# A change to a kernel

A Trainium2 kernel in raw Bass. Each change is traced through the code before it is run; then its result is given, and at the end why.

## The inputs

From the reference program:

~~~python
kernel_name = 'mk_conv_seq_d4_conv_nchw512_r4_7381de'
~~~

The reference program's inputs, by name, type and shape:

~~~text
x: float32 [16, 128, 16, 16]
L0_conv_w1: float32 [16, 256]
L0_conv_b1: float32 [16]
L0_conv_w2: float32 [128, 16]
L0_conv_b2: float32 [128]
L1_conv_reduce_w: float32 [64, 128]
L1_conv_reduce_b: float32 [64]
L1_conv_dw_w: float32 [64, 1, 3, 3]
L1_conv_dw_b: float32 [64]
L1_conv_bn_gamma: float32 [64]
L1_conv_bn_beta: float32 [64]
L1_conv_bn_mean: float32 [64]
L1_conv_bn_var: float32 [64]
L1_conv_gate_w1: float32 [8, 64]
L1_conv_gate_b1: float32 [8]
L1_conv_gate_w2: float32 [64, 8]
L1_conv_gate_b2: float32 [64]
L1_conv_temperature: float32 [8, 1, 1]
L1_conv_post_w: float32 [128, 128]
L1_conv_post_b: float32 [128]
L2_conv_gamma: float32 [128]
L2_conv_beta: float32 [128]
L2_conv_w_qkv: float32 [384, 128]
L2_conv_b_qkv: float32 [384]
L2_conv_w_proj: float32 [128, 128]
L2_conv_b_proj: float32 [128]
L3_conv_Wq: float32 [128, 128, 3, 3]
L3_conv_Wk: float32 [128, 128, 3, 3]
L3_conv_Wv: float32 [128, 128, 3, 3]
L3_conv_Wc: float32 [128, 128, 3, 3]
L3_conv_gamma: float32 [128]
L3_conv_beta: float32 [128]
~~~

## The kernel

This version passes the check below. Parts that the changes do not touch are left out, as marked.

~~~python
from contextlib import ExitStack
import numpy as np
import concourse.bass as bass
from concourse import mybir
N, C, H, W = 16, 128, 16, 16
HW = H * W
PAIRS = N // 2
PX = 2 * HW
P = 128
CH = HW // P
HID0 = 2 * C // 16
MID = C // 2
HID1 = MID // 8
HEADS = 8
DH = C // HEADS
SLOT = 32
QUADS = HEADS * SLOT // P
TAPS = 9
PW = W + 2
GC = C // 32
GPX = P // N
BATCH = 4
BATCHES = HW // GPX // BATCH
L2_SCALE = DH ** -0.5
L3_SCALE = float(1.0 / np.sqrt(np.float32(C)))
FAR = -1e30
STAGE = {1: 0, 3: 1, 4: 2, 5: 3, 6: 4, 7: 5, 9: 6, 10: 7, 11: 8, 13: 9, 14: 10, 15: 11, 16: 12, 17: 13, 18: 14,
         20: 15, 21: 16}
STAGES = 17
SLOTS = 3 * HEADS
TAPS_IN = [0, 0, 0, 1, 2, 2, 2, 2, 3, 1, 1, 1, 1, 1, 1, 0, 3, 1, 1, 1, 1, 1, 1, 0]
CONV_OUT = {7: 0, 14: 1, 22: 2}
TAPS_END = (2, 1, 3, 2)
LAG = 2
OUT_SLOT = 2 * HEADS + LAG
F32 = mybir.dt.float32
F32R = mybir.dt.float32r
ALU = mybir.AluOpType
ACT = mybir.ActivationFunctionType
X = mybir.AxisListType.X
SMALL = [("ident", P), ("lo_rows", 1), ("hi_rows", 1), ("one_row", 1), ("sign_b", 1),
         ("w1x", HID0), ("w1o", HID0), ("w2", C), ("b1", 1), ("b2", 1),
         ("reduce_w", MID), ("reduce_b", 1), ("dw", TAPS), ("dw_b", 1), ("bn_gamma", 1), ("bn_beta", 1),
         ("bn_mean", 1), ("bn_var", 1), ("gb1", 1), ("gb2", 1), ("bq", QUADS), ("bv", 1), ("bproj", 1),
         ("wproj", C),
         ("gw1", 2 * HID1), ("gw2", P), ("fwd", CH * 2 * P), ("mask1", P), ("mask3", P), ("group", P),
         ("mean_all", P), ("inv_aa", HW), ("inv_bb", HW), ("inv_ab", HW), ("even_a", HW), ("even_b", HW),
# ... lines 48 to 54 left out
SMALL_W = _o
FIRST_W = AT["gw1"][0]
def program(nc, x, small, convs, out):
    with ExitStack() as ctx:
        def sb(name, shape, dt=F32):
            return ctx.enter_context(nc.sbuf_tensor(name, shape, dt))
        def sem(name):
            return ctx.enter_context(nc.semaphore(name))
        cst = sb("cst", [P, SMALL_W])
        def c(name, rows=P, r0=0):
            a, b = AT[name]
            return cst[r0:r0 + rows, a:b]
# ... lines 67 to 76 left out
        pow_half = sb("pow_half", [P, N])
# ... lines 78 to 84 left out
        o0 = sb("o0", [P, 2, HW])
        diff0 = sb("diff0", [P, 2, HW])
# ... lines 87 to 154 left out
        pads_1 = v_flat.rearrange("p (e m h w) -> p e m h w", e=2, m=2, w=PW)
        pad_hi = [pads[:, 0, :, :, :], pads_1[:, 0, :, :, :]]
        pad_lo = [pads[:, 1, :, :, :], pads_1[:, 1, :, :, :]]
        qkv3 = [sb(n, [P, N * HW]) for n in ("q3", "k3", "v3")]
        nmax3 = sb("nmax3", [P, 2, BATCH])
        att3_sum = sb("att3_sum", [P, 2, BATCH])
        att3_inv = sb("att3_inv", [P, BATCH])
        logit3 = [prob[:, n, :, :].rearrange("p k x -> p (k x)") for n in range(2)]
        att3 = [x1[:, :, :].rearrange("p m x -> p (m x)"), x2[:, :, :].rearrange("p m x -> p (m x)")]
        att3_n = [x_in[:, :, :].rearrange("p m x -> p (m x)"), xn[:, :, :].rearrange("p m x -> p (m x)")]
        att3_t = [o0[:, :, :].rearrange("p m x -> p (m x)"), diff0[:, :, :].rearrange("p m x -> p (m x)")]
        v3_t = nmax2[:, :, :, :, :].rearrange("p s k q c -> p s (k q) c")
        w3 = qk[:, :, :, :].rearrange("p s q x -> p (s q x)")
        w3_hi, w3_lo = w3[:, 0:TAPS * C], w3[:, TAPS * C:2 * TAPS * C]
        virt = qkv3[0]
        act3 = qkv3[1]
        y = qkv3[2]
        stats3 = sb("stats3", [P, N, 6])
        msq3 = sb("msq3", [P, N, 2])
        tm3 = sb("tm3", [P, N])
        tmv3 = sb("tmv3", [P, N, 2])
        var3 = sb("var3", [P, N])
        rstd3 = sb("rstd3", [P, N])
        la = sb("la", [P, N])
        lma = sb("lma", [P, N])
        lb = sb("lb", [P, N])
        bank = [ctx.enter_context(nc.psum_tensor(f"bank{n}", [P, 512], F32)) for n in range(8)]
        FRONT = (0, 1)
        S_BANK = 2
        ST_BANK = (3, 4)
        O_BANK = (5, 6)
        H_BANK = (S_BANK, FRONT[1])
        CONV = 7
        def s_bank(n):
            if n < HEADS:
                return O_BANK[n % 2]
            return O_BANK[1] if n < HEADS + HEADS // 2 + LAG and n % 2 else S_BANK
        def s_before(n):
            return max([k + 1 for k in range(n) if s_bank(k) == s_bank(n)], default=0)
# ... lines 194 to 216 left out
        st_done, st_exp, pv_done, den_done, h_scaled = sem("st_done"), sem("st_exp"), sem("pv_done"), sem("den_done"), sem("h_scaled")
        o2_copied, ot_done, x2_res_done = sem("o2_copied"), sem("ot_done"), sem("x2_res_done")
        ht_done, ht_copied, proj_done, x3_done = sem("ht_done"), sem("ht_copied"), sem("proj_done"), sem("x3_done")
        x3_kept = sem("x3_kept")
        pad_hi_done, pad_lo_done, conv_done, conv_copied = sem("pad_hi_done"), sem("pad_lo_done"), sem("conv_done"), sem("conv_copied")
        dot3_done, v3t_done, logit3_done, nmax3_done = sem("dot3_done"), sem("v3t_done"), sem("logit3_done"), sem("nmax3_done")
        att3_exp, att3_inv_done, att3_scaled, att3t_done = sem("att3_exp"), sem("att3_inv_done"), sem("att3_scaled"), sem("att3t_done")
        att3t_copied, v3t_copied, virt_done, virt_copied = sem("att3t_copied"), sem("v3t_copied"), sem("virt_done"), sem("virt_copied")
        ln_chain, tot3_done, var3_done, rstd3_done, ln_ready = sem("ln_chain"), sem("tot3_done"), sem("var3_done"), sem("rstd3_done"), sem("ln_ready")
        act3_done, last_hi, last_lo, last_conv = sem("act3_done"), sem("last_hi"), sem("last_lo"), sem("last_conv")
        y_done, y_stored = sem("y_done"), sem("y_stored")
        def tiled(t):
            return t[:, :].rearrange("p (t n x) -> p n t x", n=N, x=GPX)
        def halves(t):
            return t[:, :, :].rearrange("p m (e k) -> p m e k", e=2)
        def after(eng, s, value):
            if not (isinstance(value, int) and value <= 0):
                eng.wait_ge(s, value)
        x_d = x.rearrange("n c h w -> c n (h w)")
        out_d = out.rearrange("n c h w -> c n (h w)")
        block = ctx.enter_context(nc.Block())
        @block.sync
        def _(sp):
            sp.dma_start(x_in[:, :, :], x_d[:, 0:2, :]).then_inc(x_loaded, 16)
            sp.dma_start(cst[:, 0:FIRST_W], small[:, 0:FIRST_W]).then_inc(cst_loaded, 16)
            sp.dma_start(cst[:, FIRST_W:], small[:, FIRST_W:]).then_inc(cst2_loaded, 16)
            def load_weights(k):
                if k:
                    sp.wait_ge(w_split, k)
                sp.dma_start(w_stage[:, :], convs[:, k * TAPS * C:(k + 1) * TAPS * C]).then_inc(wst_loaded, 16)
            def load_x(i):
                sp.wait_ge(xt_done, i)
                sp.wait_ge(o0_done, i)
                sp.wait_ge(sum_x_done, i)
                sp.wait_ge(diff0_done, i)
                sp.dma_start(x_in[:, :, :], x_d[:, bass.ds(2 * i, 2), :]).then_inc(x_loaded, 16)
            load_weights(0)
            load_weights(1)
            load_x(1)
            load_weights(2)
            load_weights(3)
            with sp.Fori(2, PAIRS) as i:
                load_x(i)
            with sp.Fori(0, PAIRS) as i:
                sp.wait_ge(y_done, i + 1)
                sp.dma_start(out_d[:, bass.ds(2 * i, 2), :], y[:, bass.ds(i * PX, PX)]
                             .rearrange("p (m x) -> p m x", m=2)).then_inc(y_stored, 16)
            sp.wait_ge(y_stored, 16 * PAIRS)
        @block.gpsimd
        def _(pool):
            pool.memset(pow_half[:, :], -0.5).then_inc(pool_set, 1)
            pool.memset(red[:, :, :], 0.0).then_inc(pool_set, 1)
            pool.memset(pads[:, :, :, :, :].bitcast(F32), 0.0).then_inc(pool_set, 1)
# ... lines 270 to 272 left out
            pool.wait_ge(pool_set, 1)
            pool.tensor_tensor(bn_tmp[:, 1:2], bn_tmp[:, 0:1], pow_half[:, 0:1], ALU.pow).then_inc(bn_pow, 1)
            def split_weights(k, hi, lo):
                pool.wait_ge(wst_loaded, 16 * (k + 1))
                pool.tensor_copy(hi, w_stage[:, :]).then_inc(w_split_hi, 1)
                pool.wait_ge(w_split_hi, k + 1)
                pool.tensor_tensor(lo, w_stage[:, :], hi.bitcast(F32), ALU.subtract).then_inc(w_split, 1)
            def parts(k):
                return [t[:, k, :, :].rearrange("p t c -> p (t c)") for t in (w_hi, w_lo)]
            def stage(k, i):
                if k == 3:
                    pool.wait_ge(o0_scaled, 2 * i + 2)
                    pool.wait_ge(x_loaded, 16 * i + 16)
                    pool.tensor_tensor(diff0[:, :, :], x_in[:, :, :], o0[:, :, :], ALU.subtract).then_inc(diff0_done, 1)
                if k == 8:
                    pool.wait_ge(n2m_done, i + 1)
                    pool.tensor_tensor(rn[:, :], n2m[:, :], pow_half[:, 0:1], ALU.pow).then_inc(rn_done, 1)
                if k == 11:
                    pool.wait_ge(ab_copied, i + 1)
# ... lines 292 to 295 left out
                if k == 16:
                    pool.wait_ge(gvar_done, i + 1)
                    pool.tensor_tensor(grstd[:, :], gvar[:, :], pow_half[:, 0:2], ALU.pow).then_inc(grstd_done, 1)
            def residual(i):
                pool.wait_ge(x2_done, 2 * i + 2)
                after(pool, x3_done, 2 * i)
                pool.tensor_tensor(x2_res[:, :, :].rearrange("p m x -> p (m x)"),
                                   x2[:, :, :].rearrange("p m x -> p (m x)"),
                                   proj_bias[:, :].to_broadcast([P, PX]), ALU.add).then_inc(x2_res_done, 1)
            def keep(j):
                pool.wait_ge(pad_hi_done, 2 * j + 2)
                pool.tensor_copy(x3[:, bass.ds(j * PX, PX)],
                                 x3_pair[:, :, :].rearrange("p m x -> p (m x)")).then_inc(x3_kept, 1)
            def prob_low(j, n):
                pool.wait_ge(st_exp, 2 * HEADS * j + n + 1)
                if n >= 3:
                    pool.wait_ge(pv_done, 2 * HEADS * j + n - 2)
                pool.tensor_tensor(p_lo[:, n % 3, :, :], prob[:, n % 2, :, :], p_hi[:, n % 3, :, :].bitcast(F32),
                                   ALU.subtract).then_inc(p_split, 1)
            def slots(j, i=None, cj=None):
                before = not (isinstance(j, int) and j == 0)
                residual(j)
                for s in range(SLOTS):
                    if s == 3 and before:
                        keep(j - 1)
                    if s in (0, 4) and cj is None:
                        split_weights(1 + s // 4, *parts(1 + s // 4))
                    if s >= HEADS:
                        prob_low(j, s - HEADS)
                    if s in STAGE and i is not None:
                        stage(STAGE[s], i)
# ... lines 327 to 333 left out
            pool.wait_ge(vec_set, 6)
            slots(0, 1)
            with pool.Fori(2, PAIRS) as i:
                slots(i - 1, i, i - 2)
            slots(PAIRS - 1, None, PAIRS - 2)
            keep(PAIRS - 1)
            pool.wait_ge(pv_done, 2 * HEADS * PAIRS)
            pool.memset(v_flat.bitcast(F32), 0.0).then_inc(pool_set, 1)
            split_weights(3, w3_hi, w3_lo)
            pool.wait_ge(var3_done, 1)
            pool.tensor_tensor(rstd3[:, :], var3[:, :], pow_half[:, :], ALU.pow).then_inc(rstd3_done, 1)
        @block.scalar
        def _(act):
            def conv_copy(i, w):
                act.wait_ge(conv_done, 3 * i + w + 1)
                act.activation(tiled(qkv3[w])[:, bass.ds(2 * i, 2), :, :],
                               bank[CONV][:, :].rearrange("p (m t x) -> p m t x", m=2, x=GPX),
                               ACT.Copy).then_inc(conv_copied, 1)
            def stage(k, i):
                if k == 1:
# ... lines 354 to 357 left out
                if k == 2:
                    act.wait_ge(att0t_done, i + 1)
                    act.activation(att0_t[:, :, :], bank[0][:, 0:2 * C], ACT.Copy).then_inc(att0t_copied, 1)
                if k == 3:
                    act.wait_ge(o0_done, i + 1)
# ... lines 363 to 378 left out
                if k == 8:
                    act.wait_ge(dw_tap, TAPS * i + TAPS)
                    act.activation(xr[:, :], even[:, :], ACT.Relu, bias=bn_shift[:, :],
                                   scale=bn_scale[:, :], accum_out=sum_xr[:, :]).then_inc(xr_done, 1)
# ... lines 383 to 391 left out
                if k == 11:
                    act.wait_ge(dft_done, i + 1)
                    act.activation(ab[:, :, :], bank[0][:, 0:2 * P], ACT.Copy).then_inc(ab_copied, 1)
                if k == 12:
                    act.wait_ge(even_done, i + 1)
                    act.activation(even[:, :], bank[0][:, 0:HW], ACT.Copy).then_inc(even_copied, 1)
                    act.wait_ge(nmax1_done, i + 1)
                    act.activation(att1[:, :], logit1[:, :], ACT.Exp, bias=nmax1[:, :],
# ... lines 400 to 404 left out
            def o2_copy(j, m, half):
                act.wait_ge(pv_done, 2 * HEADS * j + HEADS * m + HEADS // 2 * (half + 1))
                after(act, ot_done, 2 * j + m)
                act.activation(o2[:, QUADS * half:QUADS * (half + 1), :].rearrange("p q x -> p (q x)"),
                               bank[O_BANK[half]][:, :], ACT.Copy).then_inc(o2_copied, 1)
            def h_copy(j, m):
                act.wait_ge(ht_done, 2 * j + m + 1)
                act.activation(h_c[:, m, :], bank[H_BANK[m]][:, 0:HW], ACT.Copy).then_inc(ht_copied, 1)
            def qk_high_parts(i, what):
                for q in range(QUADS):
# ... lines 415 to 422 left out
            def slots(j, i=None, cj=None):
                for s in range(SLOTS):
                    n = s - HEADS
                    if s == 1 and not (isinstance(j, int) and j == 0):
                        h_copy(j - 1, 1)
                    if n >= 0:
                        scores = bank[ST_BANK[n % 2]][:, :]
                        act.wait_ge(st_done, 2 * HEADS * j + n + 1)
                        if n >= 3:
                            act.wait_ge(pv_done, 2 * HEADS * j + n - 2)
                        act.activation(p_hi[:, n % 3, :, :], scores, ACT.Exp, scale=L2_SCALE)
                        if n >= 2:
                            act.wait_ge(p_split, 2 * HEADS * j + n - 1)
                        act.activation(prob[:, n % 2, :, :], scores, ACT.Exp, scale=L2_SCALE).then_inc(st_exp, 1)
                    if n == HEADS // 2 + LAG - 1 or n == HEADS + HEADS // 2 + LAG - 1:
                        o2_copy(j, n // HEADS, 0)
                    if n == HEADS + LAG - 1:
                        o2_copy(j, 0, 1)
                    if s == OUT_SLOT + 1:
                        h_copy(j, 0)
                    if s in CONV_OUT and cj is not None and not (i is None and CONV_OUT[s] == 2):
                        conv_copy(cj, CONV_OUT[s])
                    if s in STAGE and i is not None:
                        stage(STAGE[s], i)
                if i is not None:
                    qk_high_parts(i, "q")
                o2_copy(j, 1, 1)
                if i is not None:
                    qk_high_parts(i, "k")
# ... lines 452 to 458 left out
            slots(0, 1)
            with act.Fori(2, PAIRS) as i:
                slots(i - 1, i, i - 2)
            slots(PAIRS - 1, None, PAIRS - 2)
            h_copy(PAIRS - 1, 1)
            conv_copy(PAIRS - 2, 2)
            for w in range(3):
                conv_copy(PAIRS - 1, w)
            for b in range(BATCHES + 1):
                if b < BATCHES:
                    act.wait_ge(nmax3_done, b + 1)
                    if b >= 2:
                        act.wait_ge(att3_scaled, b - 1)
                    for g in range(BATCH):
                        act.activation(att3[b % 2][:, g * P:(g + 1) * P], logit3[b % 2][:, g * P:(g + 1) * P], ACT.Exp,
                                       bias=nmax3[:, b % 2, g:g + 1],
                                       accum_out=att3_sum[:, b % 2, g:g + 1]).then_inc(att3_exp, 1)
                    act.wait_ge(v3t_done, b + 1)
                    if b >= 2:
                        act.wait_ge(virt_done, b - 1)
                    act.activation(v3_t[:, b % 2, :, :], bank[2 + b % 2][:, :], ACT.Copy).then_inc(v3t_copied, 1)
                if b >= 1:
                    act.wait_ge(att3t_done, b)
                    act.activation(att3_t[(b - 1) % 2], bank[4 + (b - 1) % 2][:, :], ACT.Copy).then_inc(att3t_copied, 1)
            act.wait_ge(ln_ready, 1)
            with act.Fori(0, N) as n:
                act.activation(act3[:, bass.ds(n * HW, HW)].rearrange("p (t x) -> p t x", x=GPX),
                               tiled(virt)[:, bass.ds(n, 1), :, :], ACT.Relu, bias=lb[:, bass.ds(n, 1)],
                               scale=la[:, bass.ds(n, 1)]).then_inc(act3_done, 1)
        @block.vector
        def _(dve):
            dve.memset(ones_r[:, :].bitcast(F32), 1.0).then_inc(vec_set, 1)
            dve.wait_ge(cst_loaded, 16)
            dve.tensor_scalar(bn_tmp[:, 0:1], c("bn_var"), 1e-5, None, ALU.add).then_inc(vec_pre, 1)
            dve.tensor_scalar(neg_b2[:, :], c("b2"), -1.0, None, ALU.mult).then_inc(vec_set, 1)
            dve.tensor_scalar(neg_gb2[:, :], c("gb2"), -1.0, None, ALU.mult).then_inc(vec_set, 1)
            dve.tensor_scalar(bq_lo[:, :], c("bq"), c("lo_rows"), None, ALU.mult).then_inc(vec_set, 1)
            dve.tensor_tensor(bn_shift[:, :], c("dw_b"), c("bn_mean"), ALU.subtract).then_inc(vec_pre, 1)
            dve.wait_ge(bn_pow, 1)
            dve.tensor_tensor(bn_scale[:, :], bn_tmp[:, 1:2], c("bn_gamma"), ALU.mult).then_inc(vec_pre, 1)
            dve.wait_ge(vec_pre, 3)
            dve.scalar_tensor_tensor(bn_shift[:, :], bn_shift[:, :], bn_scale[:, :], c("bn_beta"),
                                     ALU.mult, ALU.add).then_inc(vec_set, 1)
            dve.wait_ge(bias_mm, 1)
            dve.tensor_tensor(proj_bias[:, :], bank[CONV][:, 0:1], c("bproj"), ALU.add).then_inc(vec_set, 1)
            dve.wait_ge(vec_set, 6)
            dve.wait_ge(pool_set, 7)
            def stage(k, i):
# ... lines 507 to 509 left out
                if k == 1:
# ... lines 511 to 513 left out
                    dve.wait_ge(att0_exp, 2 * i + 2)
                    dve.reciprocal(att0_inv[:, :], att0_sum[:, :]).then_inc(att0_inv_done, 1)
                if k == 2:
                    dve.wait_ge(x_loaded, 16 * i + 16)
                    dve.tensor_reduce(sum_x[:, :], x_in[:, :, :], X, ALU.add).then_inc(sum_x_done, 1)
                if k == 5:
                    dve.wait_ge(z0_exp, i + 1)
                    dve.tensor_scalar(z0p[:, :], z0[:, :], 1.0, None, ALU.add).then_inc(z0_chain, 1)
                    dve.wait_ge(z0_chain, 2 * i + 1)
                    dve.reciprocal(se[:, :], z0p[:, :]).then_inc(z0_chain, 1)
                    dve.wait_ge(z0_chain, 2 * i + 2)
                    dve.wait_ge(diff0_done, i + 1)
                    for m in range(2):
                        dve.scalar_tensor_tensor(x1[:, m, :], diff0[:, m, :], se[:, m:m + 1], o0[:, m, :],
                                                 ALU.mult, ALU.add).then_inc(x1_done, 1)
                if k in (6, 7, 8):
                    dve.wait_ge(red_copied, i + 1)
                    for t in range(3 * (k - 6), 3 * (k - 5)):
# ... lines 532 to 535 left out
                        else:
                            dve.wait_ge(dw_tap, TAPS * i + t)
                            dve.scalar_tensor_tensor(dwa, tap, wt, dwa, ALU.mult,
                                                     ALU.add).then_inc(dw_tap, 1)
                if k == 8:
                    dve.wait_ge(n2_done, i + 1)
# ... lines 542 to 644 left out
            def normalise(j, m):
                out_h = bank[S_BANK][:, :].rearrange("p (n w) -> p n w", w=SLOT)
                dve.wait_ge(ot_done, 2 * j + m + 1)
                dve.reciprocal(den2[:, :, :].rearrange("p k h -> p (k h)"), out_h[:, :, DH]).then_inc(den_done, 1)
                dve.wait_ge(den_done, 2 * j + m + 1)
                dve.tensor_tensor(h_t[:, :, :].rearrange("p k (h d) -> p (k h) d", d=DH), out_h[:, :, 0:DH],
                                  den2[:, :, :].rearrange("p k h -> p (k h)").unsqueeze(2)
                                  .to_broadcast([P, CH * HEADS, DH]), ALU.mult).then_inc(h_scaled, 1)
            def add_x2(j, m):
                dve.wait_ge(proj_done, 2 * j + m + 1)
                dve.wait_ge(x2_res_done, j + 1)
                after(dve, x3_kept, j)
                dve.tensor_tensor(x3_pair[:, m, :], bank[H_BANK[m]][:, HW:2 * HW], x2_res[:, m, :],
                                  ALU.add).then_inc(x3_done, 1)
            def pad(j, m):
                after(dve, conv_done, 3 * j)
                dve.wait_ge(x3_done, 2 * j + m + 1)
                x3_m = x3_pair[:, m, :].rearrange("p (h w) -> p h w", w=W)
                hi, lo = [t[0][:, m, 1:H + 1, 1:W + 1] for t in (pad_hi, pad_lo)]
                dve.tensor_copy(hi, x3_m).then_inc(pad_hi_done, 1)
                dve.wait_ge(pad_hi_done, 2 * j + m + 1)
                dve.tensor_tensor(lo, x3_m, hi.bitcast(F32), ALU.subtract).then_inc(pad_lo_done, 1)
            def slots(j, i=None):
                for s in range(SLOTS):
                    if s in (HEADS, 2 * HEADS):
                        join_max(j, s // HEADS - 1)
                    if s == 2 and not (isinstance(j, int) and j == 0):
                        add_x2(j - 1, 1)
                        pad(j - 1, 1)
                    if s < 2 * HEADS:
                        row_max(j, s)
                    if s == 3:
                        qk_low_parts(j, "k")
                    if s == 5:
                        values(j)
                    if s == OUT_SLOT:
                        normalise(j, 0)
                    if s == OUT_SLOT + 2:
                        add_x2(j, 0)
                    if s in STAGE and i is not None:
                        stage(STAGE[s], i)
                if i is not None:
                    qk_low_parts(i, "q")
                    pad(j, 0)
                normalise(j, 1)
# ... lines 690 to 694 left out
                slots(i - 1, i)
            slots(PAIRS - 1)
            add_x2(PAIRS - 1, 1)
            pad(PAIRS - 1, 0)
            pad(PAIRS - 1, 1)
            mask = c("mask3").unsqueeze(1).to_broadcast([P, BATCH, P])
            for b in range(BATCHES + 2):
                if b < BATCHES:
                    dve.wait_ge(dot3_done, b + 1)
                    if b >= 2:
                        dve.wait_ge(att3_exp, BATCH * (b - 1))
                    logits = logit3[b % 2].rearrange("p (g x) -> p g x", g=BATCH)
                    dve.scalar_tensor_tensor(logits, bank[b % 2][:, :].rearrange("p (g x) -> p g x", g=BATCH),
                                             L3_SCALE, mask, ALU.mult, ALU.add).then_inc(logit3_done, 1)
                    dve.wait_ge(logit3_done, b + 1)
                    dve.tensor_reduce(nmax3[:, b % 2, :], logits, X, ALU.max, negate=True).then_inc(nmax3_done, 1)
                a = b - 1
                if 0 <= a < BATCHES:
                    dve.wait_ge(att3_exp, BATCH * (a + 1))
                    after(dve, att3_scaled, a)
                    dve.reciprocal(att3_inv[:, :], att3_sum[:, a % 2, :]).then_inc(att3_inv_done, 1)
                    dve.wait_ge(att3_inv_done, a + 1)
                    if a >= 2:
                        dve.wait_ge(att3t_done, a - 1)
                    dve.tensor_tensor(att3_n[a % 2].rearrange("p (g x) -> p g x", g=BATCH),
                                      att3[a % 2].rearrange("p (g x) -> p g x", g=BATCH),
                                      att3_inv[:, :].unsqueeze(2).to_broadcast([P, BATCH, P]),
                                      ALU.mult).then_inc(att3_scaled, 1)
                a = b - 2
                if a >= 0:
                    dve.wait_ge(virt_done, a + 1)
                    dve.tensor_copy(virt[:, a * BATCH * P:(a + 1) * BATCH * P], bank[6 + a % 2][:, :]).then_inc(virt_copied, 1)
            dve.wait_ge(virt_copied, BATCHES)
            for n in range(N):
                dve.bn_stats(stats3[:, n, :], tiled(virt)[:, n, :, :]).then_inc(ln_chain, 1)
            k = N
            dve.wait_ge(ln_chain, k)
            dve.tensor_tensor(msq3[:, :, :], halves(stats3)[:, :, :, 1], halves(stats3)[:, :, :, 1],
                              ALU.mult).then_inc(ln_chain, 1)
            dve.wait_ge(ln_chain, k + 1)
            dve.scalar_tensor_tensor(halves(stats3)[:, :, :, 2], halves(stats3)[:, :, :, 2], 2.0 / HW,
                                     msq3[:, :, :], ALU.mult, ALU.add).then_inc(ln_chain, 1)
            dve.wait_ge(tot3_done, 1)
            dve.tensor_copy(tmv3[:, :, :].rearrange("p n k -> p (n k)"), bank[0][:, 0:2 * N]).then_inc(ln_chain, 1)
            dve.wait_ge(ln_chain, k + 3)
            dve.tensor_tensor(tm3[:, :], tmv3[:, :, 0], tmv3[:, :, 0], ALU.mult).then_inc(ln_chain, 1)
            dve.wait_ge(ln_chain, k + 4)
            dve.tensor_tensor(tm3[:, :], tmv3[:, :, 1], tm3[:, :], ALU.subtract).then_inc(ln_chain, 1)
            dve.wait_ge(ln_chain, k + 5)
            dve.tensor_scalar(var3[:, :], tm3[:, :], 1e-5, None, ALU.add).then_inc(var3_done, 1)
            dve.wait_ge(rstd3_done, 1)
            dve.tensor_scalar(la[:, :], rstd3[:, :], c("ln_gamma"), None, ALU.mult).then_inc(ln_chain, 1)
            dve.wait_ge(ln_chain, k + 6)
            dve.tensor_tensor(lma[:, :], tmv3[:, :, 0], la[:, :], ALU.mult).then_inc(ln_chain, 1)
            dve.wait_ge(ln_chain, k + 7)
            dve.tensor_scalar(lb[:, :], lma[:, :], -1.0, c("ln_beta"), ALU.mult, ALU.add).then_inc(ln_ready, 1)
            def split_act(i, s):
                dve.wait_ge(act3_done, 4 * i + 2 * s + 2)
                after(dve, last_conv, 2 * i + s - 1)
                r = act3[:, bass.ds((2 * i + s) * PX, PX)].rearrange("p (m h w) -> p m h w", m=2, w=W)
                for m in range(2):
                    dve.tensor_copy(pad_hi[s][:, m, 1:H + 1, 1:W + 1], r[:, m, :, :]).then_inc(last_hi, 1)
                dve.wait_ge(last_hi, 4 * i + 2 * s + 2)
                for m in range(2):
                    ins = dve.tensor_tensor(pad_lo[s][:, m, 1:H + 1, 1:W + 1], r[:, m, :, :],
                                            pad_hi[s][:, m, 1:H + 1, 1:W + 1].bitcast(F32), ALU.subtract)
                ins.then_inc(last_lo, 1)
            def add_residual(i, s):
                dve.wait_ge(last_conv, 2 * i + s + 1)
                dve.tensor_tensor(y[:, bass.ds((2 * i + s) * PX, PX)], bank[s][:, :],
                                  x3[:, bass.ds((2 * i + s) * PX, PX)], ALU.add).then_inc(y_done, 1)
            def last_round(i):
                split_act(i, 0)
                if not (isinstance(i, int) and i == 0):
                    add_residual(i - 1, 1)
                split_act(i, 1)
                add_residual(i, 0)
            dve.wait_ge(x3_kept, PAIRS)
            dve.wait_ge(conv_done, 3 * PAIRS)
            dve.wait_ge(pool_set, 8)
            last_round(0)
# ... lines 776 to 779 left out
        def _(pe):
# ... lines 781 to 974 left out
            def heads_t(j, m):
                pe.wait_ge(h_scaled, 2 * j + m + 1)
                for k in range(CH):
                    ins = tr(bank[H_BANK[m]][:, k * P:(k + 1) * P], h_t[:, k, :], ident)
                ins.then_inc(ht_done, 1)
            def project_out(j, m):
                pe.wait_ge(ht_copied, 2 * j + m + 1)
                mm(bank[H_BANK[m]][:, HW:2 * HW], c("wproj"), h_c[:, m, :], start=True, stop=True).then_inc(proj_done, 1)
            def convolve(j, t0, t1):
                for t in range(t0, t1):
                    if t == 0:
                        pe.wait_ge(pad_lo_done, 2 * j + 2)
                    elif t % TAPS == 0:
                        pe.wait_ge(conv_copied, 3 * j + t // TAPS)
                    conv_taps(t // TAPS, 0, bank[CONV][:, :], t % TAPS, t % TAPS + 1, conv_done)
            def slots(j, i=None, cj=None):
                before = not (isinstance(j, int) and j == 0)
                taps = 3 * TAPS - (sum(TAPS_END) if i is None else 0)
                for s in range(SLOTS):
                    n = s - HEADS
                    if n in (0, HEADS):
                        maxima_t(j, n // HEADS)
                    if n >= 0 and n % HEADS:
                        scores_t(j, n)
                    if n < HEADS:
                        scores(j, s)
                    if s == 1:
                        project(j, "v")
                    if s == 1 and before:
                        heads_t(j - 1, 1)
                    if s == 2 and before:
                        project_out(j - 1, 1)
                    if cj is not None:
                        convolve(cj, min(sum(TAPS_IN[:s]), taps), min(sum(TAPS_IN[:s + 1]), taps))
                    if n >= LAG:
                        values(j, n - LAG)
                    if s == OUT_SLOT:
                        result_t(j, 0)
                    if s == OUT_SLOT + 1:
                        heads_t(j, 0)
                    if s == OUT_SLOT + 2:
                        project_out(j, 0)
                    if s in STAGE and i is not None:
                        stage(STAGE[s], i)
                    if n in (0, HEADS):
                        scores_t(j, n)
                values(j, 2 * HEADS - 2)
                if i is not None:
                    project(i, "q")
                    values(j, 2 * HEADS - 1)
                    project(i, "k")
                    result_t(j, 1)
                    if cj is not None:
                        pe.wait_ge(conv_copied, 3 * cj + 3)
                else:
                    for k, step in enumerate((lambda: values(j, 2 * HEADS - 1), lambda: result_t(j, 1),
                                              lambda: heads_t(j, 1), lambda: project_out(j, 1))):
                        convolve(cj, taps, taps + TAPS_END[k])
                        taps += TAPS_END[k]
                        step()
                    pe.wait_ge(conv_copied, 3 * cj + 3)
            pe.wait_ge(cst_loaded, 16)
            mm(bank[CONV][:, 0:1], c("wproj"), c("bv"), start=True, stop=True).then_inc(bias_mm, 1)
# ... lines 1038 to 1041 left out
                project(0, what)
            slots(0, 1)
            pe.wait_ge(w_split, 3)
            with pe.Fori(2, PAIRS) as i:
                slots(i - 1, i, i - 2)
            slots(PAIRS - 1, None, PAIRS - 2)
            convolve(PAIRS - 1, 0, 3 * TAPS)
            pe.wait_ge(conv_copied, 3 * PAIRS)
            pe.wait_ge(x3_done, 2 * PAIRS)
            q3, k3, v3 = qkv3
            def dots(b):
                if b >= 2:
                    pe.wait_ge(logit3_done, b - 1)
                for g in range(BATCH):
                    px = slice((b * BATCH + g) * P, (b * BATCH + g + 1) * P)
                    ins = mm(bank[b % 2][:, g * P:(g + 1) * P], q3[:, px], k3[:, px], start=True, stop=True)
                ins.then_inc(dot3_done, 1)
                if b >= 2:
                    pe.wait_ge(v3t_copied, b - 1)
                for g in range(BATCH):
                    px = slice((b * BATCH + g) * P, (b * BATCH + g + 1) * P)
                    ins = tr(bank[2 + b % 2][:, g * C:(g + 1) * C], v3[:, px], ident)
                ins.then_inc(v3t_done, 1)
            for b in range(BATCHES + 2):
                if b < BATCHES:
                    dots(b)
                a = b - 2
                if a >= 0:
                    pe.wait_ge(att3t_copied, a + 1)
                    pe.wait_ge(v3t_copied, a + 1)
                    if a >= 2:
                        pe.wait_ge(virt_copied, a - 1)
                    for g in range(BATCH):
                        ins = mm(bank[6 + a % 2][:, g * P:(g + 1) * P], v3_t[:, a % 2, g, :],
                                 att3_t[a % 2][:, g * P:(g + 1) * P], start=True, stop=True)
                    ins.then_inc(virt_done, 1)
                a = b - 1
                if 0 <= a < BATCHES:
                    pe.wait_ge(att3_scaled, a + 1)
                    if a >= 2:
                        pe.wait_ge(att3t_copied, a - 1)
                    for g in range(BATCH):
                        ins = tr(bank[4 + a % 2][:, g * P:(g + 1) * P], att3_n[a % 2][:, g * P:(g + 1) * P], ident)
                    ins.then_inc(att3t_done, 1)
            pe.wait_ge(ln_chain, N + 2)
            mm(bank[0][:, 0:2 * N], c("mean_all"), halves(stats3)[:, :, 0, 1:3], start=True, stop=False)
            mm(bank[0][:, 0:2 * N], c("mean_all"), halves(stats3)[:, :, 1, 1:3], start=False, stop=True).then_inc(tot3_done, 1)
            pe.wait_ge(ln_ready, 1)
            pe.wait_ge(w_split, 4)
            def last_convs(i):
                for s in range(2):
                    pe.wait_ge(last_lo, 2 * i + s + 1)
                    after(pe, y_done, 2 * i + s - 1)
                    conv_taps(3, s, bank[s][:, :], 0, TAPS, last_conv)
# ... lines 1096 to 1098 left out
def constants():
    t = {"ident": np.eye(P, dtype=np.float32)}
    r = np.arange(P)
    t["mask1"] = np.where(r[:, None] // HID1 == r[None, :] // HID1, 0.0, FAR)
    t["mask3"] = np.where(r[:, None] % GPX == r[None, :] % GPX, 0.0, FAR)
    t["group"] = np.where(r[:, None] // GC == r[None, :] // GC, 0.5 / GC, 0.0)
    t["mean_all"] = np.full((P, P), 0.5 / P)
    half = [(0, 0), (0, W // 2), (H // 2, 0), (H // 2, W // 2)]
    pairs, seen = [], set(half)
    for u in range(H):
        for v in range(W):
            if (u, v) not in seen:
                pairs.append((u, v))
# ... lines 1112 to 1131 left out
_OUT = ((N, C, H, W), "float32")
def kernel(**inputs):
# ... lines 1134 to 1175 left out
    ap = {k: nc.dram_tensor(k, v.shape, _mybir.dt.from_np(v.dtype), kind="ExternalInput").ap()
          for k, v in arrays.items()}
    out = nc.dram_tensor("out", _OUT[0], _mybir.dt.from_np(_np.dtype(_OUT[1])), kind="ExternalOutput").ap()
# ... lines 1179 to 1182 left out
~~~

## The check

Each version is built for the chip and then run in the instruction-level simulator with its race detector on. The run must end, and the outputs must be finite and agree with the reference within bounds. A version can fail by a data race, a semaphore race, a deadlock, NaN or inf, wrong values, a read of memory that it has not written, or a refusal by the build. The simulator fills memory that was never written with NaN and refuses most reads of bytes that still belong to an earlier tile. The race detector takes semaphore waits and drains, with what follows from them, as order. Queue order serves between TensorE's matmuls and transposes, except in the row-tile case below; on another engine it does not order a compute instruction's write after an earlier compute instruction's read, whatever the distance. It also counts as data races, when nothing orders them, two engines on one PSUM bank and 32-partition quadrant, reads included; two matmuls from different row tiles of one tiling mode into one bank and quadrant; and two Pool instructions in which different Q7 cores both read or both write the same 16 partitions, the cores being counted from each operand's start partition. A wait on an engine's compute instruction covers its earlier compute instructions. Most reads of SBUF or PSUM bytes last written under another tensor's name are refused, padding included.

## Change 1, to the kernel above

~~~diff
--- before.py
+++ after.py
@@ -30,7 +30,9 @@
 SLOTS = 3 * HEADS
 TAPS_IN = [0, 0, 0, 1, 2, 2, 2, 2, 3, 1, 1, 1, 1, 1, 1, 0, 3, 1, 1, 1, 1, 1, 1, 0]
 CONV_OUT = {7: 0, 14: 1, 22: 2}
-TAPS_END = (2, 1, 3, 2)
+LN_GROUPS = (slice(0, 2), slice(2, N))
+TAPS_V = (2, 2, 1, 1, 1, 1, 1)
+TAPS_END = (1, 1, 3, 2)
 LAG = 2
 OUT_SLOT = 2 * HEADS + LAG
 F32 = mybir.dt.float32
@@ -38,6 +40,7 @@
 ALU = mybir.AluOpType
 ACT = mybir.ActivationFunctionType
 X = mybir.AxisListType.X
+XY = mybir.AxisListType.XY
 SMALL = [("ident", P), ("lo_rows", 1), ("hi_rows", 1), ("one_row", 1), ("sign_b", 1),
          ("w1x", HID0), ("w1o", HID0), ("w2", C), ("b1", 1), ("b2", 1),
          ("reduce_w", MID), ("reduce_b", 1), ("dw", TAPS), ("dw_b", 1), ("bn_gamma", 1), ("bn_beta", 1),
@@ -158,21 +161,21 @@
         qkv3 = [sb(n, [P, N * HW]) for n in ("q3", "k3", "v3")]
         nmax3 = sb("nmax3", [P, 2, BATCH])
         att3_sum = sb("att3_sum", [P, 2, BATCH])
-        att3_inv = sb("att3_inv", [P, BATCH])
+        att3_inv = sb("att3_inv", [P, 2, BATCH])
         logit3 = [prob[:, n, :, :].rearrange("p k x -> p (k x)") for n in range(2)]
         att3 = [x1[:, :, :].rearrange("p m x -> p (m x)"), x2[:, :, :].rearrange("p m x -> p (m x)")]
         att3_n = [x_in[:, :, :].rearrange("p m x -> p (m x)"), xn[:, :, :].rearrange("p m x -> p (m x)")]
-        att3_t = [o0[:, :, :].rearrange("p m x -> p (m x)"), diff0[:, :, :].rearrange("p m x -> p (m x)")]
+        sq3 = [o0[:, :, :].rearrange("p m x -> p (m x)"), diff0[:, :, :].rearrange("p m x -> p (m x)")]
         v3_t = nmax2[:, :, :, :, :].rearrange("p s k q c -> p s (k q) c")
         w3 = qk[:, :, :, :].rearrange("p s q x -> p (s q x)")
         w3_hi, w3_lo = w3[:, 0:TAPS * C], w3[:, TAPS * C:2 * TAPS * C]
-        virt = qkv3[0]
-        act3 = qkv3[1]
+        att3_t = qkv3[0]
+        virt = qkv3[1]
+        act3 = qkv3[0]
         y = qkv3[2]
-        stats3 = sb("stats3", [P, N, 6])
-        msq3 = sb("msq3", [P, N, 2])
+        sum3 = sb("sum3", [P, 2, 2, N])
         tm3 = sb("tm3", [P, N])
-        tmv3 = sb("tmv3", [P, N, 2])
+        tmv3 = sb("tmv3", [P, 2, N])
         var3 = sb("var3", [P, N])
         rstd3 = sb("rstd3", [P, N])
         la = sb("la", [P, N])
@@ -222,11 +225,14 @@
         dot3_done, v3t_done, logit3_done, nmax3_done = sem("dot3_done"), sem("v3t_done"), sem("logit3_done"), sem("nmax3_done")
         att3_exp, att3_inv_done, att3_scaled, att3t_done = sem("att3_exp"), sem("att3_inv_done"), sem("att3_scaled"), sem("att3t_done")
         att3t_copied, v3t_copied, virt_done, virt_copied = sem("att3t_copied"), sem("v3t_copied"), sem("virt_done"), sem("virt_copied")
+        sq3_done, sum3_done = sem("sq3_done"), sem("sum3_done")
         ln_chain, tot3_done, var3_done, rstd3_done, ln_ready = sem("ln_chain"), sem("tot3_done"), sem("var3_done"), sem("rstd3_done"), sem("ln_ready")
         act3_done, last_hi, last_lo, last_conv = sem("act3_done"), sem("last_hi"), sem("last_lo"), sem("last_conv")
         y_done, y_stored = sem("y_done"), sem("y_stored")
         def tiled(t):
             return t[:, :].rearrange("p (t n x) -> p n t x", n=N, x=GPX)
+        def batch(b):
+            return slice(b * BATCH * P, (b + 1) * BATCH * P)
         def halves(t):
             return t[:, :, :].rearrange("p m (e k) -> p m e k", e=2)
         def after(eng, s, value):
@@ -337,11 +343,19 @@
                 slots(i - 1, i, i - 2)
             slots(PAIRS - 1, None, PAIRS - 2)
             keep(PAIRS - 1)
-            pool.wait_ge(pv_done, 2 * HEADS * PAIRS)
+            for b in range(BATCHES):
+                pool.wait_ge(att3_inv_done, b + 1)
+                if b >= 2:
+                    pool.wait_ge(att3t_done, b - 1)
+                pool.tensor_tensor(att3_n[b % 2].rearrange("p (g x) -> p g x", g=BATCH),
+                                   att3[b % 2].rearrange("p (g x) -> p g x", g=BATCH),
+                                   att3_inv[:, b % 2, :].unsqueeze(2).to_broadcast([P, BATCH, P]),
+                                   ALU.mult).then_inc(att3_scaled, 1)
             pool.memset(v_flat.bitcast(F32), 0.0).then_inc(pool_set, 1)
             split_weights(3, w3_hi, w3_lo)
-            pool.wait_ge(var3_done, 1)
-            pool.tensor_tensor(rstd3[:, :], var3[:, :], pow_half[:, :], ALU.pow).then_inc(rstd3_done, 1)
+            for g, cols in enumerate(LN_GROUPS):
+                pool.wait_ge(var3_done, 1)
+                pool.tensor_tensor(rstd3[:, cols], var3[:, cols], pow_half[:, cols], ALU.pow).then_inc(rstd3_done, 1)
         @block.scalar
         def _(act):
             def conv_copy(i, w):
@@ -462,9 +476,9 @@
             slots(PAIRS - 1, None, PAIRS - 2)
             h_copy(PAIRS - 1, 1)
             conv_copy(PAIRS - 2, 2)
-            for w in range(3):
-                conv_copy(PAIRS - 1, w)
-            for b in range(BATCHES + 1):
+            conv_copy(PAIRS - 1, 0)
+            conv_copy(PAIRS - 1, 1)
+            for b in range(BATCHES + 2):
                 if b < BATCHES:
                     act.wait_ge(nmax3_done, b + 1)
                     if b >= 2:
@@ -473,18 +487,34 @@
                         act.activation(att3[b % 2][:, g * P:(g + 1) * P], logit3[b % 2][:, g * P:(g + 1) * P], ACT.Exp,
                                        bias=nmax3[:, b % 2, g:g + 1],
                                        accum_out=att3_sum[:, b % 2, g:g + 1]).then_inc(att3_exp, 1)
+                a = b - 2
+                if a >= 0:
+                    act.wait_ge(att3t_done, a + 1)
+                    act.activation(att3_t[:, batch(a)], bank[4 + a % 2][:, :], ACT.Copy).then_inc(att3t_copied, 1)
+            conv_copy(PAIRS - 1, 2)
+            for b in range(BATCHES + 1):
+                if b < BATCHES:
                     act.wait_ge(v3t_done, b + 1)
                     if b >= 2:
                         act.wait_ge(virt_done, b - 1)
                     act.activation(v3_t[:, b % 2, :, :], bank[2 + b % 2][:, :], ACT.Copy).then_inc(v3t_copied, 1)
-                if b >= 1:
-                    act.wait_ge(att3t_done, b)
-                    act.activation(att3_t[(b - 1) % 2], bank[4 + (b - 1) % 2][:, :], ACT.Copy).then_inc(att3t_copied, 1)
-            act.wait_ge(ln_ready, 1)
-            with act.Fori(0, N) as n:
+                a = b - 1
+                if a >= 0:
+                    act.wait_ge(virt_done, a + 1)
+                    if a >= 2:
+                        act.wait_ge(sum3_done, 2 * (a - 1))
+                    act.activation(virt[:, batch(a)], bank[6 + a % 2][:, :], ACT.Copy).then_inc(virt_copied, 1)
+                    act.activation(sq3[a % 2], bank[6 + a % 2][:, :], ACT.Square).then_inc(sq3_done, 1)
+            def affine_relu(n):
                 act.activation(act3[:, bass.ds(n * HW, HW)].rearrange("p (t x) -> p t x", x=GPX),
                                tiled(virt)[:, bass.ds(n, 1), :, :], ACT.Relu, bias=lb[:, bass.ds(n, 1)],
                                scale=la[:, bass.ds(n, 1)]).then_inc(act3_done, 1)
+            act.wait_ge(ln_ready, 1)
+            affine_relu(0)
+            affine_relu(1)
+            act.wait_ge(ln_ready, 2)
+            with act.Fori(2, N) as n:
+                affine_relu(n)
         @block.vector
         def _(dve):
             dve.memset(ones_r[:, :].bitcast(F32), 1.0).then_inc(vec_set, 1)
@@ -698,7 +728,7 @@
             pad(PAIRS - 1, 0)
             pad(PAIRS - 1, 1)
             mask = c("mask3").unsqueeze(1).to_broadcast([P, BATCH, P])
-            for b in range(BATCHES + 2):
+            for b in range(BATCHES + 1):
                 if b < BATCHES:
                     dve.wait_ge(dot3_done, b + 1)
                     if b >= 2:
@@ -709,45 +739,31 @@
                     dve.wait_ge(logit3_done, b + 1)
                     dve.tensor_reduce(nmax3[:, b % 2, :], logits, X, ALU.max, negate=True).then_inc(nmax3_done, 1)
                 a = b - 1
-                if 0 <= a < BATCHES:
+                if a >= 0:
                     dve.wait_ge(att3_exp, BATCH * (a + 1))
-                    after(dve, att3_scaled, a)
-                    dve.reciprocal(att3_inv[:, :], att3_sum[:, a % 2, :]).then_inc(att3_inv_done, 1)
-                    dve.wait_ge(att3_inv_done, a + 1)
                     if a >= 2:
-                        dve.wait_ge(att3t_done, a - 1)
-                    dve.tensor_tensor(att3_n[a % 2].rearrange("p (g x) -> p g x", g=BATCH),
-                                      att3[a % 2].rearrange("p (g x) -> p g x", g=BATCH),
-                                      att3_inv[:, :].unsqueeze(2).to_broadcast([P, BATCH, P]),
-                                      ALU.mult).then_inc(att3_scaled, 1)
-                a = b - 2
-                if a >= 0:
-                    dve.wait_ge(virt_done, a + 1)
-                    dve.tensor_copy(virt[:, a * BATCH * P:(a + 1) * BATCH * P], bank[6 + a % 2][:, :]).then_inc(virt_copied, 1)
-            dve.wait_ge(virt_copied, BATCHES)
-            for n in range(N):
-                dve.bn_stats(stats3[:, n, :], tiled(virt)[:, n, :, :]).then_inc(ln_chain, 1)
-            k = N
-            dve.wait_ge(ln_chain, k)
-            dve.tensor_tensor(msq3[:, :, :], halves(stats3)[:, :, :, 1], halves(stats3)[:, :, :, 1],
-                              ALU.mult).then_inc(ln_chain, 1)
-            dve.wait_ge(ln_chain, k + 1)
-            dve.scalar_tensor_tensor(halves(stats3)[:, :, :, 2], halves(stats3)[:, :, :, 2], 2.0 / HW,
-                                     msq3[:, :, :], ALU.mult, ALU.add).then_inc(ln_chain, 1)
-            dve.wait_ge(tot3_done, 1)
-            dve.tensor_copy(tmv3[:, :, :].rearrange("p n k -> p (n k)"), bank[0][:, 0:2 * N]).then_inc(ln_chain, 1)
-            dve.wait_ge(ln_chain, k + 3)
-            dve.tensor_tensor(tm3[:, :], tmv3[:, :, 0], tmv3[:, :, 0], ALU.mult).then_inc(ln_chain, 1)
-            dve.wait_ge(ln_chain, k + 4)
-            dve.tensor_tensor(tm3[:, :], tmv3[:, :, 1], tm3[:, :], ALU.subtract).then_inc(ln_chain, 1)
-            dve.wait_ge(ln_chain, k + 5)
-            dve.tensor_scalar(var3[:, :], tm3[:, :], 1e-5, None, ALU.add).then_inc(var3_done, 1)
-            dve.wait_ge(rstd3_done, 1)
-            dve.tensor_scalar(la[:, :], rstd3[:, :], c("ln_gamma"), None, ALU.mult).then_inc(ln_chain, 1)
-            dve.wait_ge(ln_chain, k + 6)
-            dve.tensor_tensor(lma[:, :], tmv3[:, :, 0], la[:, :], ALU.mult).then_inc(ln_chain, 1)
-            dve.wait_ge(ln_chain, k + 7)
-            dve.tensor_scalar(lb[:, :], lma[:, :], -1.0, c("ln_beta"), ALU.mult, ALU.add).then_inc(ln_ready, 1)
+                        dve.wait_ge(att3_scaled, a - 1)
+                    dve.reciprocal(att3_inv[:, a % 2, :], att3_sum[:, a % 2, :]).then_inc(att3_inv_done, 1)
+            for b in range(BATCHES):
+                if b >= 2:
+                    dve.wait_ge(tot3_done, b - 1)
+                for k, (source, ready) in enumerate(((virt[:, batch(b)], virt_copied), (sq3[b % 2], sq3_done))):
+                    dve.wait_ge(ready, b + 1)
+                    dve.tensor_reduce(sum3[:, b % 2, k, :], source.rearrange("p (g n x) -> p n g x", n=N, x=GPX), XY,
+                                      ALU.add).then_inc(sum3_done, 1)
+            dve.wait_ge(tot3_done, BATCHES)
+            dve.tensor_copy(tmv3[:, :, :].rearrange("p k n -> p (k n)"), bank[0][:, 0:2 * N]).then_inc(ln_chain, 1)
+            dve.wait_ge(ln_chain, 1)
+            dve.tensor_tensor(tm3[:, :], tmv3[:, 0, :], tmv3[:, 0, :], ALU.mult).then_inc(ln_chain, 1)
+            dve.wait_ge(ln_chain, 2)
+            dve.scalar_tensor_tensor(var3[:, :], tmv3[:, 1, :], 1e-5, tm3[:, :], ALU.add, ALU.subtract).then_inc(var3_done, 1)
+            for g, cols in enumerate(LN_GROUPS):
+                dve.wait_ge(rstd3_done, g + 1)
+                dve.tensor_scalar(la[:, cols], rstd3[:, cols], c("ln_gamma"), None, ALU.mult).then_inc(ln_chain, 1)
+                dve.wait_ge(ln_chain, 2 * g + 3)
+                dve.tensor_tensor(lma[:, cols], tmv3[:, 0, cols], la[:, cols], ALU.mult).then_inc(ln_chain, 1)
+                dve.wait_ge(ln_chain, 2 * g + 4)
+                dve.tensor_scalar(lb[:, cols], lma[:, cols], -1.0, c("ln_beta"), ALU.mult, ALU.add).then_inc(ln_ready, 1)
             def split_act(i, s):
                 dve.wait_ge(act3_done, 4 * i + 2 * s + 2)
                 after(dve, last_conv, 2 * i + s - 1)
@@ -1045,48 +1061,56 @@
             with pe.Fori(2, PAIRS) as i:
                 slots(i - 1, i, i - 2)
             slots(PAIRS - 1, None, PAIRS - 2)
-            convolve(PAIRS - 1, 0, 3 * TAPS)
-            pe.wait_ge(conv_copied, 3 * PAIRS)
+            convolve(PAIRS - 1, 0, 2 * TAPS)
+            pe.wait_ge(conv_copied, 3 * PAIRS - 1)
             pe.wait_ge(x3_done, 2 * PAIRS)
             q3, k3, v3 = qkv3
-            def dots(b):
-                if b >= 2:
-                    pe.wait_ge(logit3_done, b - 1)
-                for g in range(BATCH):
-                    px = slice((b * BATCH + g) * P, (b * BATCH + g + 1) * P)
-                    ins = mm(bank[b % 2][:, g * P:(g + 1) * P], q3[:, px], k3[:, px], start=True, stop=True)
-                ins.then_inc(dot3_done, 1)
-                if b >= 2:
-                    pe.wait_ge(v3t_copied, b - 1)
-                for g in range(BATCH):
-                    px = slice((b * BATCH + g) * P, (b * BATCH + g + 1) * P)
-                    ins = tr(bank[2 + b % 2][:, g * C:(g + 1) * C], v3[:, px], ident)
-                ins.then_inc(v3t_done, 1)
+            def tile(b, g):
+                return slice((b * BATCH + g) * P, (b * BATCH + g + 1) * P)
+            taps = 2 * TAPS
             for b in range(BATCHES + 2):
                 if b < BATCHES:
-                    dots(b)
+                    if b >= 2:
+                        pe.wait_ge(logit3_done, b - 1)
+                    for g in range(BATCH):
+                        ins = mm(bank[b % 2][:, g * P:(g + 1) * P], q3[:, tile(b, g)], k3[:, tile(b, g)],
+                                 start=True, stop=True)
+                    ins.then_inc(dot3_done, 1)
+                if b < len(TAPS_V):
+                    convolve(PAIRS - 1, taps, taps + TAPS_V[b])
+                    taps += TAPS_V[b]
                 a = b - 2
                 if a >= 0:
-                    pe.wait_ge(att3t_copied, a + 1)
-                    pe.wait_ge(v3t_copied, a + 1)
-                    if a >= 2:
-                        pe.wait_ge(virt_copied, a - 1)
-                    for g in range(BATCH):
-                        ins = mm(bank[6 + a % 2][:, g * P:(g + 1) * P], v3_t[:, a % 2, g, :],
-                                 att3_t[a % 2][:, g * P:(g + 1) * P], start=True, stop=True)
-                    ins.then_inc(virt_done, 1)
-                a = b - 1
-                if 0 <= a < BATCHES:
                     pe.wait_ge(att3_scaled, a + 1)
                     if a >= 2:
                         pe.wait_ge(att3t_copied, a - 1)
                     for g in range(BATCH):
                         ins = tr(bank[4 + a % 2][:, g * P:(g + 1) * P], att3_n[a % 2][:, g * P:(g + 1) * P], ident)
                     ins.then_inc(att3t_done, 1)
-            pe.wait_ge(ln_chain, N + 2)
-            mm(bank[0][:, 0:2 * N], c("mean_all"), halves(stats3)[:, :, 0, 1:3], start=True, stop=False)
-            mm(bank[0][:, 0:2 * N], c("mean_all"), halves(stats3)[:, :, 1, 1:3], start=False, stop=True).then_inc(tot3_done, 1)
-            pe.wait_ge(ln_ready, 1)
+            pe.wait_ge(conv_copied, 3 * PAIRS)
+            for b in range(BATCHES + 3):
+                if b < BATCHES:
+                    if b >= 2:
+                        pe.wait_ge(v3t_copied, b - 1)
+                    for g in range(BATCH):
+                        ins = tr(bank[2 + b % 2][:, g * C:(g + 1) * C], v3[:, tile(b, g)], ident)
+                    ins.then_inc(v3t_done, 1)
+                a = b - 1
+                if 0 <= a < BATCHES:
+                    pe.wait_ge(att3t_copied, a + 1)
+                    pe.wait_ge(v3t_copied, a + 1)
+                    if a >= 2:
+                        pe.wait_ge(sq3_done, a - 1)
+                    for g in range(BATCH):
+                        ins = mm(bank[6 + a % 2][:, g * P:(g + 1) * P], v3_t[:, a % 2, g, :], att3_t[:, tile(a, g)],
+                                 start=True, stop=True)
+                    ins.then_inc(virt_done, 1)
+                a = b - 3
+                if a >= 0:
+                    pe.wait_ge(sum3_done, 2 * a + 2)
+                    mm(bank[0][:, 0:2 * N], c("mean_all"), sum3[:, a % 2, :, :], start=(a == 0),
+                       stop=(a == BATCHES - 1)).then_inc(tot3_done, 1)
+            pe.wait_ge(ln_ready, 2)
             pe.wait_ge(w_split, 4)
             def last_convs(i):
                 for s in range(2):
@@ -1102,7 +1126,7 @@
     t["mask1"] = np.where(r[:, None] // HID1 == r[None, :] // HID1, 0.0, FAR)
     t["mask3"] = np.where(r[:, None] % GPX == r[None, :] % GPX, 0.0, FAR)
     t["group"] = np.where(r[:, None] // GC == r[None, :] // GC, 0.5 / GC, 0.0)
-    t["mean_all"] = np.full((P, P), 0.5 / P)
+    t["mean_all"] = np.full((P, P), 1.0 / (C * HW))
     half = [(0, 0), (0, W // 2), (H // 2, 0), (H // 2, W // 2)]
     pairs, seen = [], set(half)
     for u in range(H):
~~~

### Trace

1. The diff, hunk by hunk.
   - Constants: `LN_GROUPS`, `TAPS_V`, `TAPS_END = (1, 1, 3, 2)`, `XY`.
   - Buffers: `att3_inv` gains two slots. `sq3` is on `o0`/`diff0`. `att3_t` and `act3` are on `qkv3[0]`, `virt` is on `qkv3[1]`. `sum3` replaces `stats3`/`msq3`, and `tmv3` becomes [P, 2, N].
   - Semaphores `sq3_done`, `sum3_done`; helper `batch`.
   - Pool: takes over the scaling into `att3_n`, drops the `pv_done` wait, splits the `rstd3` pow.
   - ScalarE: two loops with the last `conv_copy` between them, copies banks 6/7 to `virt`, squares, splits the affine.
   - VectorE: reciprocal only, then sums and a shorter statistics chain.
   - TensorE: two loops, with the last nine taps inside the first; `mean_all` matmuls accumulate in bank 0.
   - `mean_all` becomes 1/(C*HW).

2. Tap counts. `TAPS_IN` sums to 27: 12 through s=8, 18 at s=14, 21 at s=16. With `i` None, `taps` = 27 - 7 = 20, so s=16 issues taps 18 and 19. Tap 18 waits for `conv_copied` 3*cj+2, which ScalarE gives at s=14. The tail issues 20, 21, 22-24, 25-26 and reaches 27. `TAPS_V` sums to 9, so trips 0 to 6 issue taps 18 to 26 of pair 7. Its tap 18 needs `conv_copied` 23, already waited for. No tap is lost.

3. Could the dots read an unfinished q3 or k3? `pe.wait_ge(conv_copied, 3 * PAIRS - 1)` is 23: all copies up to w=1 of pair 7. Copy 24 writes only v3. The v3 transposes come after `pe.wait_ge(conv_copied, 3 * PAIRS)`, which also frees bank 7 before virt batch 1 writes it.

4. First loop, BATCHES = 256/8/4 = 8.
   - TensorE b=0,1: dots in banks 0,1. b=2: waits `logit3_done` 1, dots, then `att3_scaled` 1.
   - VectorE b=1: after `dot3_done` 2 it waits `att3_exp` 4 and gives `att3_inv_done` 1; Pool then scales. ScalarE b=0 needs only `nmax3_done` 1.
   - Middle, b=5: TensorE waits `logit3_done` 4, `att3_scaled` 4, `att3t_copied` 2. ScalarE gave the latter at b=3 after `att3t_done` 2, from TensorE b=3.
   - Last: TensorE b=9 needs `att3_scaled` 8. Pool's b=7 waits `att3_inv_done` 8 and `att3t_done` 6 (TensorE b=7). VectorE b=8 supplies the reciprocal after `att3_exp` 32. ScalarE's ninth and tenth trips drain batches 6 and 7.
   No cycle appears.

5. Are the rotating slots safe with Pool as reader? ScalarE rewrites `att3[b % 2]` and `att3_sum` after `att3_scaled` b-1, which is batch b-2; Pool had waited on that batch's reciprocal, so the sum read is covered too. VectorE rewrites `att3_inv[:, a % 2, :]` after `att3_scaled` a-1, again batch a-2. Pool rewrites `att3_n` after `att3t_done` b-1, the transpose of b-2. `logit3` and `nmax3` keep `att3_exp` 4(b-1). Every distance is exactly two.

6. Pool's first writes. `att3_n[0]` is `x_in`, which Pool itself read for `diff0`. The printed VectorE stage waits `diff0_done`, and Pool waits on a later VectorE reciprocal. Earlier TensorE and ScalarE work reaches Pool through `dot3_done`, `nmax3_done`, `att3_exp`, `att3_inv_done`.
   The removed `pv_done` wait guarded `v_flat` against TensorE. The same chain begins at dots issued after every `values`, so the memset is still ordered, and w3 over `qk` likewise. The running convolution of pair 7 reads `pads`, w_hi and w_lo, while the memset touches only `v_flat`. Pool operands are all SBUF, and they start at partition 0, so each core keeps its partitions.

7. Can `att3_t` overwrite live q3? ScalarE writes `batch(a)` after `att3t_done` a+1. That transpose is issued in TensorE trip a+2, after dots a; matmuls finish in program order, as the Trainium skill's TensorE page says. Columns agree: a*512 to a*512+511. Later dots read other columns. `virt` over k3 begins after ScalarE's first loop saw `att3t_done` 8, past all dots. Both are the same tensor names, so the name rule is untouched.

8. Second loop.
   - TensorE b=0: transposes to bank 2. b=1: bank 3, then virt 0 into bank 6 after `v3t_copied` 1. b=3: virt 2 returns to bank 6 after `sq3_done` 1, the later of ScalarE's two reads of that bank; it covers the copy.
   - ScalarE rewrites `v3_t[:, b % 2]` after `virt_done` b-1. It rewrites `sq3[a % 2]` after `sum3_done` 2(a-1), both sums of batch a-2.
   - VectorE batch 2 waits `tot3_done` 1, from TensorE b=3 after `sum3_done` 2. Middle: ScalarE a=5 needs `sum3_done` 8, so VectorE batch 3, so `tot3_done` 2, so TensorE b=4. Last: a=7 needs 12, batch 5, `tot3_done` 4, TensorE b=6, which itself needs `sq3_done` 4. TensorE b=10 takes `sum3_done` 16 and gives `tot3_done` 8. This closes without a cycle.

9. PSUM collisions and accumulation. Phase one uses banks 0,1 (VectorE reads), 4,5 (ScalarE) and 7; phase two uses 2,3, 6,7 and 0. Bank 0's first total follows `sum3_done` 2, hence VectorE's last logit read. `start=(a == 0)` clears the bits once, and only totals enter bank 0 until `tot3_done` 8. Banks 4 and 5 follow `att3_scaled`, so earlier ScalarE reads are past. The PSUM page's per-quadrant bits cause no second group here.

10. Values. "p (g n x) -> p n g x" gives 16, 4, 8 with strides 8, 128, 1. XY folds the last two to [P, 16]. Eight accumulated totals sum 256 pixels and 128 channels, and 1/32768 gives mean and mean square. Bank 0 columns are k-major, matching `tmv3` "p (k n)". (msq + 1e-5) - mean² is the variance plus epsilon. The printed use of `mean_all` is only this; parts of constants and stage are left out, so another use cannot be judged.

11. Statistics counts. `ln_chain`: copy 1, square 2; group 0 la 3, lma 4; group 1 la 5, lma 6. The waits are 1, 2, 3, 4, 5, 6. Pool waits `var3_done` 1 twice and needs no more. ScalarE does images 0 and 1 after `ln_ready` 1 while VectorE writes columns 2:16, which are disjoint. `act3` over `att3_t` follows `ln_ready`, after `tot3_done` 8 and every virt matmul. TensorE waits `ln_ready` 2 before reusing bank 0.

12. Size: `stats3` and `msq3` give back 512 bytes a partition and `sum3` takes 256, so space shrinks. Two semaphores are added against the 256 on the core, of which some are reserved. `y` on v3 is written after all transposes.

13. The riskiest access is `att3_t` written into q3 while dots still run, closed by `act.wait_ge(att3t_done, a + 1)`; next is the `v_flat` memset, closed by `pool.wait_ge(att3_inv_done, b + 1)`. No fault was found, and a pass is forecast. Residual doubt lies in the left-out lines and the builder's view of the new reduce.

Verdict before the run: it passes the check (chance of passing: 88 in 100).

### Result

The version passed the check.

## Why change 1 passed

A near version failed with a data race:

~~~text
PsumBankConflict: PSUM bank conflict (core 0): Activation READ(bank6) and the earlier DVE READ(bank6) both use PSUM bank 6, partitions 0-31, and nothing orders them: the earlier instruction is DVE instruction #690 and engine Activation is only synchronized with DVE instructions through #689.
Prior Instruction I-1792 : DVE TensorReduce wait:S[virt_done]>=1 out=[dt.float32@sum3_set:[[64, 128], [1, 16]]] in=[dt.float32@bank6_set:[[512, 128], [8, 16], [128, 4], [1, 8]]] op=AluOpType.add axis=AxisListType.XY  update:S[sum3_done]++1
[cut]
~~~

From that version to this one:

~~~diff
--- before.py
+++ after.py
@@ -504,6 +504,6 @@
                     if a >= 2:
                         act.wait_ge(sum3_done, 2 * (a - 1))
+                    act.activation(virt[:, batch(a)], bank[6 + a % 2][:, :], ACT.Copy).then_inc(virt_copied, 1)
                     act.activation(sq3[a % 2], bank[6 + a % 2][:, :], ACT.Square).then_inc(sq3_done, 1)
-                    act.activation(virt[:, batch(a)], bank[6 + a % 2][:, :], ACT.Copy).then_inc(virt_copied, 1)
             def affine_relu(n):
                 act.activation(act3[:, bass.ds(n * HW, HW)].rearrange("p (t x) -> p t x", x=GPX),
@@ -748,5 +748,5 @@
                 if b >= 2:
                     dve.wait_ge(tot3_done, b - 1)
-                for k, (source, ready) in enumerate(((bank[6 + b % 2][:, :], virt_done), (sq3[b % 2], sq3_done))):
+                for k, (source, ready) in enumerate(((virt[:, batch(b)], virt_copied), (sq3[b % 2], sq3_done))):
                     dve.wait_ge(ready, b + 1)
                     dve.tensor_reduce(sum3[:, b % 2, k, :], source.rearrange("p (g n x) -> p n g x", n=N, x=GPX), XY,
@@ -1101,6 +1101,5 @@
                     pe.wait_ge(v3t_copied, a + 1)
                     if a >= 2:
-                        pe.wait_ge(virt_copied, a - 1)
-                        pe.wait_ge(sum3_done, 2 * (a - 1))
+                        pe.wait_ge(sq3_done, a - 1)
                     for g in range(BATCH):
                         ins = mm(bank[6 + a % 2][:, g * P:(g + 1) * P], v3_t[:, a % 2, g, :], att3_t[:, tile(a, g)],
~~~

The delicate place is the evacuation of banks 6 and 7. After `virt_done`, ScalarE reads each bank twice: Copy into `virt`, then Square into `sq3`. The rule comes from the message and the Trainium skill's PSUM page: two engines must not touch one bank and quadrant unordered, even when both only read.

In the near version VectorE summed `bank[6 + b % 2][:, :]` gated by `virt_done`. That is the same event that releases ScalarE, so nothing ordered the two readers. The message shows exactly this: a DVE TensorReduce with `wait:S[virt_done]>=1` on bank 6, and an unordered Activation read. It does not say whether that read was the Square or the Copy.

Here the VectorE source is `virt[:, batch(b)]` with `virt_copied`, so VectorE reads only SBUF and ScalarE is the banks' sole reader. Copy comes before Square, so `pe.wait_ge(sq3_done, a - 1)` follows the later read and covers both before TensorE refills the bank. The near version's extra `sum3_done` wait on TensorE ordered the refill, not the two readers.

By the PSUM page such a read pair raises `PSUM_COLLISION` on trn2 and mostly returns wrong data, if the reads overlap in time. Not run on a chip.

The trace in hindsight. The forecast was right. Step 8 decided it: "virt 2 returns to bank 6 after `sq3_done` 1, the later of ScalarE's two reads of that bank". It treats ScalarE as the only reader, which the printed lines confirm, though it never states that VectorE's sums read only SBUF. The recounts hold: `TAPS_V` sums to 9, ScalarE's a=7 needs `sum3_done` 12, and `tot3_done` ends at 8. Step 10 left other uses of `mean_all` open because lines are left out; step 13 doubted the builder's view of the XY reduce. The pass settles both for this check, not for the chip.

To carry over. When a change adds a second consumer of a PSUM bank, check that the two engines' reads are ordered against each other, not only against the matmul that fills the bank and the one that refills it.
